# A change to a kernel

A Trainium2 kernel in raw Bass. Each change is traced through the code before it is run; then its result is given, and at the end why.

## The inputs

From the reference program:

~~~python
kernel_name = 'mk_audio_tower_d2_tok_audfeat256_r4_43ecfc'
~~~

The reference program's inputs, by name, type and shape:

~~~text
x: float32 [32, 750, 64]
L0_tok_score_proj: float32 [64, 1]
L0_attn_ln_gamma: float32 [64]
L0_attn_ln_beta: float32 [64]
L0_attn_Wq: float32 [64, 64]
L0_attn_bq: float32 [64]
L0_attn_Wk: float32 [64, 64]
L0_attn_bk: float32 [64]
L0_attn_Wv: float32 [64, 64]
L0_attn_bv: float32 [64]
L0_attn_Wpos: float32 [64, 64]
L0_attn_u_bias: float32 [4, 16]
L0_attn_v_bias: float32 [4, 16]
L0_attn_Wout: float32 [64, 64]
L0_attn_bout: float32 [64]
L0_ffn_gate_w: float32 [64, 8]
L0_ffn_gate_b: float32 [8]
L0_ffn_W1: float32 [8, 64, 128]
L0_ffn_b1: float32 [8, 128]
L0_ffn_W2: float32 [8, 128, 64]
L0_ffn_b2: float32 [8, 64]
L1_attn_x_r: float32 [8, 2048, 64]
L1_attn_y: float32 [8, 2048, 64]
L1_attn_W_in: float32 [64, 64]
L1_attn_b_in: float32 [64]
L1_attn_W_slice: float32 [8, 64]
L1_attn_b_slice: float32 [64]
L1_attn_temperature: float32 [1, 8, 1, 1]
L1_attn_W_q: float32 [8, 8]
L1_attn_b_q: float32 [8]
L1_attn_W_k: float32 [8, 8]
L1_attn_b_k: float32 [8]
L1_attn_W_v: float32 [8, 8]
L1_attn_b_v: float32 [8]
L1_attn_W_out: float32 [64, 64]
L1_attn_b_out: float32 [64]
L1_ffn_hl_w: float32 [4, 16, 64]
L1_ffn_hl_b: float32 [4, 16]
L1_ffn_wq: float32 [4, 4, 16, 16]
L1_ffn_wk: float32 [4, 16, 16]
L1_ffn_wv: float32 [4, 16, 16]
L1_ffn_gate_w: float32 [4, 4, 64]
L1_ffn_gate_b: float32 [4, 4]
L1_ffn_ln_g: float32 [16]
L1_ffn_ln_b: float32 [16]
L1_ffn_fc1_w: float32 [16, 16]
L1_ffn_fc1_b: float32 [16]
L1_ffn_fc2_w: float32 [16, 16]
L1_ffn_fc2_b: float32 [16]
L1_ffn_fnorm_g: float32 [16]
L1_ffn_fnorm_b: float32 [16]
L1_ffn_fgate_w: float32 [4, 64]
~~~

## The kernel

This version passes the check below. Parts that the changes do not touch are left out, as marked.

~~~python
from contextlib import ExitStack
import numpy as np
import concourse.bass as bass
from concourse import mybir
F32 = mybir.dt.float32
BF16 = mybir.dt.bfloat16
ALU = mybir.AluOpType
ACT = mybir.ActivationFunctionType
AX = mybir.AxisListType.X
NB = 32
N_IN = 750
S = N_IN // 2
D = 64
TP = 125
# ... lines 15 to 18 left out
HS, DS, G = 8, 8, 64
PS = HS // 2
DS1 = DS + 1
HE, EE, DH2 = 4, 4, 16
QE = HE * EE
# ... lines 24 to 28 left out
class Pack:
    def __init__(self):
        self.parts, self.at, self.width = [], {}, 0
# ... lines 32 to 72 left out
    last = np.zeros((TP, NT, H0))
# ... lines 74 to 118 left out
def weight_layout(w):
# ... lines 120 to 162 left out
    k.add("b2", np.tile(m["b2"], (3, 1)))
# ... lines 164 to 189 left out
    for n in range(HE):
        rows = slice(n * DH2, (n + 1) * DH2)
        for e in range(EE):
# ... lines 193 to 196 left out
    gw = z(128, EE, HE * EE)
    for n in range(HE):
        for e in range(EE):
            gw[32 * n:32 * n + DH2, e, n * EE:(n + 1) * EE] = l["gate_w"][n, :, e * DH2:(e + 1) * DH2].T
# ... lines 201 to 212 left out
class Tally:
    def __init__(self, sem):
        self.sem, self.base, self.n = sem, 0, 0
# ... lines 216 to 218 left out
    def wait(self, eng):
        eng.wait_ge(self.sem, self.base + self.n)
# ... lines 221 to 223 left out
def wait(eng, sem, value):
    if not isinstance(value, int) or value > 0:
        eng.wait_ge(sem, value)
# ... lines 227 to 245 left out
def alive(b, n):
    return not isinstance(b, int) or 0 <= b < n
class Core:
    def __init__(self, nc, ctx, packs, nb):
        self.nc, self.nb = nc, nb
        fpack, bpack, wpack = packs
        self.sb = lambda name, shape, dt=F32: ctx.enter_context(nc.sbuf_tensor(name, shape, dt))
        self.sem = lambda name: nc.alloc_semaphore(name=name)
        self.fc = self.sb("fconst", [128, fpack.width])
        self.bc = self.sb("bconst", [128, bpack.width], BF16)
        self.wc = self.sb("weights", [128, wpack.width])
        self.F = lambda name: fpack.view(self.fc, name)
        self.B = lambda name: bpack.view(self.bc, name)
        self.W = lambda name: wpack.view(self.wc, name)
        self.bank = ctx.enter_context(nc.psum_tensor("psum", [128, 8, 512], F32))
        self.h = self.sb("h_all", [TP, nb, NT * D])
        self.half = self.sb("minus_half", [TP, 4 * NT])
def score_tokens(k, x_dram, fpack_dram, bpack_dram, wpack_dram, s_dram, t):
    nc, nb = k.nc, k.nb
# ... lines 265 to 274 left out
    with ExitStack() as ctx:
        xs = ctx.enter_context(nc.sbuf_tensor("x_chunks", [TP, 2, chunk, D], F32))
        prod = ctx.enter_context(nc.sbuf_tensor("prod", [TP, chunk, D], F32))
        s_rows = ctx.enter_context(nc.sbuf_tensor("s_rows", [128, 2, TP], F32))
        block = ctx.enter_context(nc.Block())
# ... lines 280 to 295 left out
        def _(dve):
            own = Tally(dve_own)
            nc.vector.memset(k.half[:], -0.5).then_inc(half_set, 1)
            own.link(dve, nc.vector.memset(t.xT[:], 0.0))
            own.up(nc.vector.memset(t.xT[D:D + 2], 1.0))
            own.up(nc.vector.memset(t.xn[:, :, D:], 0.0))
            own.up(nc.vector.memset(t.ctx[:, :, D:], 0.0))
            own.up(nc.vector.memset(t.RW[:], 0.0))
            own.up(nc.vector.memset(t.maxT[:], 0.0))
# ... lines 305 to 356 left out
class SelectAttend:
    def __init__(self, k, ctx):
        nb = k.nb
        sb = lambda name, shape, dt=F32: ctx.enter_context(k.nc.sbuf_tensor(name, shape, dt))
        self.x = sb("x_tokens", [TP, 2, CI, D])
        self.score = sb("score", [TP, nb * CI])
        self.gate = sb("gate", [TP, nb * CI])
        self.s_row = sb("s_row", [TP, 2, N_IN])
        self.s_loc = sb("s_loc", [TP, CI])
        self.xg = sb("x_gated", [TP, CI, D])
        self.counted = sb("counted", [TP, N_IN], BF16)
        self.rank = sb("rank", [TP, CI])
        self.hot = sb("one_hot", [TP, CI, S])
        self.h_new = sb("h_new", [TP, NT * D])
        self.stats = sb("stats", [TP, NT, 6])
        self.mv = sb("mean_var", [TP, NT, 2])
        self.rstd = sb("rstd", [TP, NT])
        self.xn = sb("xn", [TP, NT, 128])
        self.xT = sb("xT", [96, 2, S + 1])
        self.RW = sb("RW", [96, 2, H0 * D])
        self.rot = sb("rot", [128, 4, S])
        self.Q = sb("Q", [128, 2 * H0, 2, S])
        self.K = sb("K", [128, 2, H0, S])
        self.q_tok = sb("q_tok", [TP, NT, D])
        self.v_aug = sb("v_aug", [TP, 2, NT, 128])
        self.v_next = sb("v_next", [TP, 2, NT, D])
        self.qk = sb("qk_next", [TP, NT, D])
        self.s_next = sb("s_next", [TP, NT, H0])
        self.mx = sb("mx", [TP, NT, H0])
        self.neg_max = sb("neg_max", [TP, NT, 96], BF16)
        self.maxT = sb("maxT", [96, 2, S], BF16)
        self.e_next = sb("e_next", [TP, 2, NT * H0])
        self.E = sb("E", [TP, 3, 2, 500])
        self.cT = sb("cT", [128, S])
        self.e_v = sb("e_v", [TP, NT * H0, DH])
        self.den = sb("den", [TP, NT, H0])
        self.ctx = sb("ctx", [TP, NT, 128])
        self.ctxT = sb("ctxT", [96, S])
    def Qb(self, par):
        return self.Q[:, par * H0:(par + 1) * H0]
def select_attend(k, t, x_dram, s_dram):
    nc, nb, F, B, W, bank = k.nc, k.nb, k.F, k.B, k.W, k.bank
    sem = lambda n: k.sem("a_" + n)
    row_loaded, x_loaded, ranked, hot_ready, gathered, h_copied = map(sem, ("row_loaded", "x_loaded", "ranked", "hot", "gathered", "h_copied"))
    var_ready, rstd_ready, xn_ready, x_turned, xT_ready = map(sem, ("var", "rstd", "xn", "x_turned", "xT"))
# ... lines 402 to 404 left out
    m_ready, m_free, e_ready, e_done, pv_done = map(sem, ("m_ready", "m_free", "e_ready", "e_done", "pv_done"))
    neg_ready, neg_turned, maxT_ready, snext_ready, enext_ready = map(sem, ("neg", "neg_turned", "maxT", "snext", "enext"))
    cT_ready, ctx_turned, tok_ready, ctx_ready, ctxT_turned, ctxT_ready, out_ready, out_added = map(
        sem, ("cT", "c_turned", "tok", "ctx", "ctx_turned", "ctxT", "out", "out_added"))
# ... lines 409 to 411 left out
    def k_unit(jt):
        return ((0, TP * jt, 0, TP * (NT - jt)), (1, 0, TP * (NT - jt), TP * (jt + 1)))
# ... lines 414 to 416 left out
    with nc.Block() as block:
# ... lines 418 to 432 left out
        def _(pe):
            def project(b, par):
                xT = t.xT[:, par, :]
# ... lines 436 to 443 left out
                x = xT[:, 0:S]
                full = lambda bk: bank[:, bk, 0:S]
                tile = lambda it: xT[:, it * TP:(it + 1) * TP]
                after = lambda it: xT[:, it * TP + 1:(it + 1) * TP + 1]
# ... lines 448 to 455 left out
            def scores_for_exp(b, par, n):
                jt, hp = pairs[n]
                if n == 0:
                    pe.wait_ge(maxT_ready, b + 1)
                wait(pe, e_done, b * 6 + n)
                for i in range(2):
                    h = 2 * hp + i
                    out = bank[0:TP, 4 + i, :]
                    key = t.K[0:rows(h), par, h, jt * TP:(jt + 1) * TP]
                    for part, q0, c0, cols in k_unit(jt):
                        nc.tensor.matmul(out[:, c0:c0 + cols], key, t.Qb(par)[0:rows(h), h, part, q0:q0 + cols],
                                         start=part == 0, stop=False, skip_group_check=True)
                        nc.tensor.matmul(out[:, c0:c0 + cols], B("pick_head")[:, h, :], t.maxT[:, par, q0:q0 + cols],
                                         start=False, stop=False, skip_group_check=True)
                    nc.tensor.matmul(out[:, 0:TP], B("ident_b")[0:TP, 0:TP], B("m_low_k"),
                                     start=False, stop=False, skip_group_check=True)
                    w = TP if jt == 0 else 2 * TP
                    last = nc.tensor.matmul(out[:, 4 * TP - w:4 * TP], B("ident_b")[0:TP, 0:TP],
                                            B("m_up_k")[:, 2 * TP - w:], start=False, stop=True, skip_group_check=True)
                last.then_inc(e_ready, 1)
            def scores_for_max(b, par, n):
                it, hp = pairs[n]
                if n == 0:
                    pe.wait_ge(Q_rows, (b + 1) * 2)
                    pe.wait_ge(pa_free, b * 5 + 5)
                wait(pe, m_free, b * 6 + n)
                for i in range(2):
                    h = 2 * hp + i
                    out = bank[0:TP, 6 + i, :]
                    for part, j0, c0, cols in q_unit(it):
                        nc.tensor.matmul(out[:, c0:c0 + cols], t.Qb(par)[0:rows(h), h, part, it * TP:(it + 1) * TP],
                                         t.K[0:rows(h), par, h, j0:j0 + cols],
                                         start=part == 0, stop=False, skip_group_check=True)
                    nc.tensor.matmul(out[:, it * TP:(it + 1) * TP], B("ident_b")[0:TP, 0:TP], B("m_low_q"),
                                     start=False, stop=False, skip_group_check=True)
                    w = TP if it == NT - 1 else 2 * TP
                    c0 = TP * (it + 1)
                    last = nc.tensor.matmul(out[:, c0:c0 + w], B("ident_b")[0:TP, 0:TP], B("m_up_q")[:, 0:w],
                                            start=False, stop=True, skip_group_check=True)
                last.then_inc(m_ready, 1)
            def weigh_values(b, par, n):
                jt, hp = pairs[n]
                pe.wait_ge(e_done, b * 6 + n + 1)
                if n == 0:
                    wait(pe, out_added, b)
                for part, q0, c0, cols in k_unit(jt):
                    for i in range(2):
                        h = 2 * hp + i
                        last = nc.tensor.matmul(bank[32 * h:32 * h + 32, 3, q0:q0 + cols],
                                                t.v_aug[:, par, jt, 32 * h:32 * h + 32],
                                                t.E[:, n % 3, i, c0:c0 + cols],
                                                start=(jt == 0 and part == 0), stop=(jt == NT - 1 and part == 1),
                                                skip_group_check=True)
                last.then_inc(pv_done, 1)
            def finish(b):
                pe.wait_ge(cT_ready, b + 1)
                for it in range(NT):
                    last = nc.tensor.transpose(bank[0:TP, 3, it * 128:(it + 1) * 128],
                                               t.cT[:, it * TP:(it + 1) * TP], F("ident"))
                last.then_inc(ctx_turned, 1)
                pe.wait_ge(ctx_ready, b + 1)
                for it in range(NT):
                    last = nc.tensor.transpose(bank[:, 3, it * TP:(it + 1) * TP], t.ctx[:, it, :],
# ... lines 519 to 525 left out
            def turn_max(b):
                pe.wait_ge(neg_ready, b + 1)
                wait(pe, pa_free, b * 5 + 5)
                for it in range(NT):
                    last = nc.tensor.matmul(bank[0:96, 2, it * TP:(it + 1) * TP], t.neg_max[:, it, :],
                                            B("ident_b")[0:TP, 0:TP], start=True, stop=True)
                last.then_inc(neg_turned, 1)
            def gather(b, par):
# ... lines 534 to 542 left out
                for it in range(NT):
                    last = nc.tensor.transpose(bank[:, 0, it * TP:(it + 1) * TP], t.xn[:, it, :],
                                               F("ident")[0:TP, 0:TP])
                last.then_inc(x_turned, 1)
            def step(r, par):
                b1, b2 = r - 1, r - 2
                if alive(b1, nb):
                    if not isinstance(b1, int) or b1 > 0:
                        pe.wait_ge(maxT_ready, b1)
                    project(b1, 1 - par)
                for n in range(6):
                    if alive(b2, nb):
                        scores_for_exp(b2, par, n)
                    if alive(b1, nb):
                        scores_for_max(b1, 1 - par, n)
                    if alive(b2, nb) and n:
                        weigh_values(b2, par, n - 1)
                if alive(b2, nb):
                    weigh_values(b2, par, 5)
                    finish(b2)
                if alive(b1, nb):
                    turn_max(b1)
# ... lines 565 to 568 left out
        def _(dve):
# ... lines 570 to 597 left out
            def negate_max(b):
                dve.wait_ge(m_free, b * 6 + 6)
                own.link(dve, nc.vector.tensor_tensor(t.mx[:], t.mx[:], t.s_next[:], ALU.max))
                wait(dve, neg_turned, b)
                nc.vector.tensor_scalar(t.neg_max[:, :, 0:H0], t.mx[:], -1.0, None, ALU.mult).then_inc(neg_ready, 1)
                dve.wait_ge(neg_ready, b + 1)
# ... lines 604 to 624 left out
            def finish(b, par):
# ... lines 626 to 638 left out
                for it in range(NT):
                    heads = slice(it * H0, (it + 1) * H0)
                    last = nc.vector.tensor_tensor(t.ctx[:, it, 0:D].rearrange("p (h d) -> p h d", h=H0), t.e_v[:, heads, :],
# ... lines 642 to 647 left out
            def receive(b):
# ... lines 649 to 661 left out
                for it in range(NT):
                    last = nc.vector.tensor_scalar(t.xn[:, it, 0:D], t.h_new[:, it * D:(it + 1) * D],
# ... lines 664 to 686 left out
        def _(act):
            def projections(b, par):
                n = b * 5
                wait(act, e_ready, (b - 1) * 6)
                for p in range(2):
                    dst = (t.K[:, par], t.Qb(par))
                    for i in range(2):
                        act.wait_ge(pa_ready, n + 2 * p + i + 1)
                        for h in (2 * p, 2 * p + 1):
                            at = D if h % 2 == 0 else 0
                            src = bank[at:at + 32, 2, 0:S]
                            if i == 0:
                                last = nc.scalar.copy(t.K[at:at + 32, par, h, :], src)
                            else:
                                last = nc.scalar.copy(t.Qb(par)[at:at + 32, h, :, :],
# ... lines 702 to 705 left out
                nc.scalar.copy(flat3(t.v_aug[:, par]), bank[0:TP, 2, 0:NT * 128]).then_inc(pa_free, 1)
            def exponentials(b, n):
                act.wait_ge(e_ready, b * 6 + n + 1)
                wait(act, pv_done, b * 6 + n - 2)
                nc.scalar.activation(t.E[:, n % 3], bank[0:TP, 4:6, 0:4 * TP], ACT.Exp,
                                     scale=float(D) ** -0.5).then_inc(e_done, 1)
            def finish(b):
                act.wait_ge(pv_done, b * 6 + 6)
                wait(act, ctx_turned, b)
                nc.scalar.copy(t.cT[:], bank[:, 3, 0:S]).then_inc(cT_ready, 1)
                act.wait_ge(ctxT_turned, b + 1)
                wait(act, out_ready, b)
                nc.scalar.copy(t.ctxT[0:D, :], bank[0:D, 3, 0:S]).then_inc(ctxT_ready, 1)
            def keep_max(b, par):
                act.wait_ge(neg_turned, b + 1)
                wait(act, e_ready, (b - 1) * 6)
                nc.scalar.copy(t.maxT[:, par, :], bank[0:96, 2, 0:S]).then_inc(maxT_ready, 1)
# ... lines 723 to 726 left out
            def receive(b, par):
                act.wait_ge(x_turned, b + 1)
                wait(act, pv_ready, (b - 1) * 6)
                nc.scalar.activation(t.xT[0:D, par, 0:S], bank[0:D, 0, 0:S], ACT.Identity, bias=W("beta"),
                                     scale=W("gamma")).then_inc(xT_ready, 1)
            def step(r, par):
# ... lines 733 to 735 left out
                if alive(b2, nb):
                    for n in range(6):
                        exponentials(b2, n)
# ... lines 739 to 745 left out
        def _(pool):
            own = Tally(own_pool)
            def rotations(b, par):
                wait(pool, e_ready, (b - 1) * 6)
# ... lines 750 to 763 left out
            def step(r, par):
                if alive(r - 1, nb):
                    rotations(r - 1, 1 - par)
                if alive(r, nb):
# ... lines 768 to 775 stand in the diff
        self.carry = sb("carry", [TP, 1])
        self.h, self.stats, self.mv = sb("h_loc", [TP, NT * D]), sb("stats", [TP, NT, 6]), sb("mean_var", [TP, NT, 2])
        self.rstd, self.xn, self.xT = sb("rstd", [TP, NT]), sb("xn", [TP, NT, 128]), sb("xT", [96, 2, S])
        self.copied, self.summed, self.var, self.root = sem("copied"), sem("summed"), sem("var"), sem("root")
        self.root_own, self.applied, self.turned, self.kept = sem("root_own"), sem("applied"), sem("turned"), sem("kept")
    def clear(self, dve, own):
        nc = self.k.nc
        own.link(dve, nc.vector.memset(self.xT[:], 0.0))
        own.up(nc.vector.memset(self.xT[D:D + 1], 1.0))
        own.up(nc.vector.memset(self.xn[:, :, D:], 0.0))
# ... lines 786 to 790 left out
        for it in range(NT):
# ... lines 792 to 795 left out
        for it in range(NT):
# ... lines 797 to 804 left out
    def apply(self, dve, b):
# ... lines 806 to 809 left out
        for it in range(NT):
            last = nc.vector.tensor_scalar(self.xn[:, it, 0:D], self.h[:, it * D:(it + 1) * D], self.mv[:, it, 0:1],
                                           self.rstd[:, it:it + 1], ALU.subtract, ALU.mult)
        last.then_inc(self.applied, 1)
    def turn(self, pe, b):
# ... lines 815 to 821 stand in the diff
        nc, k = self.k.nc, self.k
# ... lines 823 to 829 stand in the diff
        sb = lambda name, shape, dt=F32: ctx.enter_context(nc.sbuf_tensor("x_" + name, shape, dt))
        sem = lambda n: k.sem("x_" + n)
        norm = Norm(k, ctx, "xn_")
# ... lines 833 to 846 left out
        block = ctx.enter_context(nc.Block())
        @block.tensor
        def _(pe):
            pe.wait_ge(cleared, 1)
            def up(b, par, e):
                n = b * NE + e
                if e == 0:
                    pe.wait_ge(norm.kept, b + 1)
                    pe.wait_ge(cw_kept, b + 1)
                wait(pe, gelu_done, n - 1)
                nc.tensor.matmul(bank[:, 2 + e % 2, 0:S], W("w1")[:, e, :], norm.xT[:, par, :], start=True,
# ... lines 858 to 869 left out
            def gate(b, par):
                pe.wait_ge(norm.kept, b + 1)
                wait(pe, cw_kept, b)
                for it in range(NT):
                    last = nc.tensor.matmul(bank[0:TP, 1, it * NE:(it + 1) * NE], norm.xT[:, par, it * TP:(it + 1) * TP],
# ... lines 875 to 889 left out
                    last = nc.tensor.matmul(bank[0:TP, 7, it * D:(it + 1) * D], partsTf[:, par, cols], W("b2"),
                                            start=False, stop=True, skip_group_check=True)
# ... lines 892 to 910 left out
        def _(act):
# ... lines 912 to 916 left out
            def keep_weights(b, par):
                act.wait_ge(cw_turned, b + 1)
                wait(act, spread, (b - 1) * NE)
                nc.scalar.copy(partsT[0:3 * NE, par, :], bank[0:3 * NE, 1, 0:S])
                wait(act, out_ready, b - 1)
                nc.scalar.copy(partsTf[:, par, :], bank[0:3 * NE, 1, 0:S]).then_inc(cw_kept, 1)
            def step(r, par):
# ... lines 924 to 929 left out
                if alive(b, nb):
                    act.wait_ge(down, b * NE + NE)
                    wait(act, out_ready, b)
                    nc.scalar.copy(yT[:], bank[:, 6, 0:S]).then_inc(y_kept, 1)
# ... lines 934 to 1005 left out
def slices(k):
    nc, nb, F, B, W, bank = k.nc, k.nb, k.F, k.B, k.W, k.bank
    R = HS * DS1
    with ExitStack() as ctx:
        sb = lambda name, shape, dt=F32: ctx.enter_context(nc.sbuf_tensor("s_" + name, shape, dt))
        sem = lambda n: k.sem("s_" + n)
        norm = Norm(k, ctx, "sn_")
        WL, MB, rtemp = sb("WL", [96, HS * G]), sb("MB", [R, R]), sb("rtemp", [96, HS])
        top, neg, maxT = sb("top", [TP, NT * HS]), sb("neg", [TP, NT, 96], BF16), sb("maxT", [96, S], BF16)
        E, ET = sb("E", [TP, NT, HS * G]), sb("ET", [128, 2, PS, S])
# ... lines 1016 to 1022 left out
        t_ready, l_ready, topped, neg_ready, max_turned, max_kept = map(
# ... lines 1024 to 1033 left out
        block = ctx.enter_context(nc.Block())
        tile = lambda v, par, it: v[:, par, it * TP:(it + 1) * TP]
        @block.tensor
        def _(pe):
# ... lines 1038 to 1043 left out
            def logits(b, par):
                pe.wait_ge(norm.kept, b + 1)
                wait(pe, tok_ready, b)
                for it in range(NT):
                    last = nc.tensor.matmul(bank[0:TP, 1, it * D:(it + 1) * D], tile(norm.xT, par, it), W("w_in"),
# ... lines 1049 to 1051 left out
                for it in range(NT):
                    last = nc.tensor.matmul(bank[0:TP, 2 + it, :], tile(norm.xT, par, it), WL[:], start=True,
                                            stop=False, skip_group_check=True)
                    last.then_inc(l_ready, 1)
            def turn_max(b):
                pe.wait_ge(neg_ready, b + 1)
                wait(pe, eT_done, b * PS)
                for it in range(NT):
                    last = nc.tensor.matmul(bank[0:96, 6, it * TP:(it + 1) * TP], neg[:, it, :],
                                            B("ident_b")[0:TP, 0:TP], start=True, stop=True)
                last.then_inc(max_turned, 1)
            def less_max(b):
                pe.wait_ge(max_kept, b + 1)
                for it in range(NT):
                    last = nc.tensor.matmul(bank[0:TP, 2 + it, :], maxT[:, it * TP:(it + 1) * TP], B("pick_slices"),
                                            start=False, stop=True, skip_group_check=True)
                last.then_inc(lm_ready, 1)
            def turned_logits(b, par, p):
                wait(pe, eT_done, b * PS + p - 1)
                cols = slice(p * 128, (p + 1) * 128)
                nc.tensor.matmul(bank[:, 6 + p % 2, 0:S], WL[:, cols], norm.xT[:, par, 0:S], start=True, stop=False,
                                 skip_group_check=True)
                nc.tensor.matmul(bank[:, 6 + p % 2, 0:S], B("pick_slices")[:, cols], maxT[:], start=False, stop=True,
# ... lines 1075 to 1129 left out
            def step(r, par):
# ... lines 1131 to 1136 left out
                if one_:
                    turn_max(b1)
# ... lines 1139 to 1163 left out
        def _(act):
            def keep_max(b):
                act.wait_ge(max_turned, b + 1)
                wait(act, g_ready, b * PS)
                nc.scalar.copy(maxT[:], bank[0:96, 6, 0:S]).then_inc(max_kept, 1)
# ... lines 1169 to 1176 left out
            def keep_projected(b):
                act.wait_ge(kqv_ready, b + 1)
                wait(act, o_ready, b)
                nc.scalar.copy(kq[:], bank[0:R, 5, 0:128])
                nc.scalar.copy(vals[:], bank[:, 5, 128:128 + PS * DS]).then_inc(kq_kept, 1)
# ... lines 1182 to 1188 left out
            def step(r, par):
# ... lines 1190 to 1204 left out
                if two:
                    act.wait_ge(eA_turned, b2 + 1)
                    wait(act, o_ready, b2)
                    nc.scalar.copy(EAT[:], bank[:, 5, :]).then_inc(eAT_kept, 1)
                if alive(r, nb):
                    norm.keep(act, r, par, [(g_ready, (r - 1) * PS)])
                if two:
                    act.wait_ge(att_turned, b2 + 1)
                    wait(act, res_ready, b2)
                    nc.scalar.copy(attT[0:D, :], bank[0:D, 5, 0:S]).then_inc(attT_kept, 1)
            rounds(act, step, 2, own_x[1], nb)
        @block.vector
        def _(dve):
# ... lines 1218 to 1239 left out
            def maxima(b):
                for it in range(NT):
                    dve.wait_ge(l_ready, b * NT + it + 1)
                    wait(dve, neg_ready, b)
# ... lines 1244 to 1248 left out
                nc.vector.tensor_scalar(neg[:, :, 0:HS], top[:].rearrange("p (t h) -> p t h", t=NT), -1.0, None,
                                        ALU.mult).then_inc(neg_ready, 1)
# ... lines 1251 to 1347 left out
def first_heads(k, res):
    nc, W, bank = k.nc, k.W, k.bank
    with ExitStack() as ctx:
        norm = Norm(k, ctx, "f_")
        ready, read, own_dve = k.sem("f_ready"), k.sem("f_read"), k.sem("f_own_dve")
        block = ctx.enter_context(nc.Block())
# ... lines 1354 to 1367 left out
        def _(pe):
            for b in range(HE):
                norm.turn(pe, b)
                pe.wait_ge(norm.kept, b + 1)
                wait(pe, read, b)
                for it in range(NT):
                    last = nc.tensor.matmul(bank[0:TP, 1, it * DH2:(it + 1) * DH2],
                                            norm.xT[:, b % 2, it * TP:(it + 1) * TP],
# ... lines 1376 to 1380 left out
                norm.keep(act, b, b % 2, [(ready, b - 1)])
def query_experts(k, res, qk_dram, out):
# ... lines 1383 to 1388 stand in the diff
    RS = len(q_parts) * DH2
# ... lines 1390 to 1396 stand in the diff
        rest = sb("rest", [128, NP, S])
        Q, K = sb("Q", [RS, 3, QE, S], BF16), sb("K", [RS, 3, HE, S], BF16)
        v_aug, nz = sb("v_aug", [TP, 3, NT, 128]), sb("nz", [128, 3, S])
        top, neg, maxT = sb("top", [TP, NT, QE]), sb("neg", [TP, NT, 96], BF16), sb("maxT", [96, S], BF16)
        E, cT = sb("E", [TP, 4, 512]), sb("cT", [128, EE, S])
        FW = HE * VS + QE
        tok = sb("tok", [TP, NT * EE, FW])
        gsel = sb("gsel", [128, EE, FW])
        rs, gp, gl = sb("rs", [TP, NT * EE, HE]), sb("gp", [TP, NT * EE, QE]), sb("gl", [TP, NT, QE])
        gtop, gex, gsum = sb("gtop", [TP, NT * HE]), sb("gex", [TP, NT * HE, EE]), sb("gsum", [TP, NT * HE])
        wt, wc = sb("wt", [TP, NT, EE, HE]), sb("wc", [TP, NT * EE, D])
# ... lines 1408 to 1415 left out
        folded, set_up, p_ready, nz_ready, nz_done, v_kept = map(sem, ("folded", "set_up", "p", "nz", "nz_done", "v_kept"))
        hi_done, rest_ready, parts_done, parts_stored, stacked = map(sem, ("hi", "rest", "parts", "parts_stored", "stacked"))
        m_ready, m_read, neg_ready, neg_turned, maxT_kept = map(sem, ("m", "m_read", "neg", "neg_turned", "maxT"))
        e_ready, e_done, v_done, c_kept = map(sem, ("e", "e_done", "v_done", "c_kept"))
        sel_ready, sel_read, g_ready, gex_done, sq_ready, sq_done, vs_ready, root_done = map(
# ... lines 1421 to 1423 left out
        fo_ready, fo_turned, foT_kept, fl_ready, fs_ready, fex_done, h_ready, stored = map(
            sem, ("fo", "fo_turned", "foT", "fl", "fs", "fex", "h", "stored"))
# ... lines 1426 to 1432 stand in the diff
        def _(sp):
            rows_of = qk_dram.rearrange("(a d) p i s -> p d a i s", d=DH2)
            keys_of = qk_dram.rearrange("(h a d) p i s -> a p i d h s", a=2, d=DH2)
            def stack(b, par):
# ... lines 1437 to 1439 left out
                wait(sp, e_ready, (b - 2) * NU)
# ... lines 1441 to 1458 left out
        def _(pe):
# ... lines 1460 to 1463 left out
            pe.wait_ge(set_up, 1)
            def project(b, i):
# ... lines 1466 to 1473 stand in the diff
                    nc.tensor.matmul(bank[:, 1, 0:S], WH[:, i, :], x, start=True, stop=True).then_inc(p_ready, 1)
                elif i == NP:
# ... lines 1476 to 1486 left out
            def scores_for_max(b, par, n):
                e, u = divmod(n, UE)
                back, heads, cols = units[u]
                it = NT - 1 - back
                out = bank[0:TP, 6 + n % 2, :]
                wait(pe, m_read, b * NU + n - 1)
                for i, h in enumerate(heads):
                    nc.tensor.matmul(out[:, i * cols:(i + 1) * cols], Q[:, par, h * EE + e, it * TP:(it + 1) * TP],
                                     K[:, par, h, 0:cols], start=i == 0, stop=False, skip_group_check=True)
                mask(out, heads, cols, cols - TP, "m_low_q").then_inc(m_ready, 1)
            def scores_for_exp(b, par, n):
                e, u = divmod(n, UE)
                jt, heads, cols = units[u]
                out = bank[0:TP, 4 + n % 2, :]
                if n == 0:
                    pe.wait_ge(maxT_kept, b + 1)
                wait(pe, e_done, b * NU + n - 1)
                for i, h in enumerate(heads):
                    nc.tensor.matmul(out[:, i * cols:(i + 1) * cols], K[:, par, h, jt * TP:(jt + 1) * TP],
                                     Q[:, par, h * EE + e, jt * TP:S], start=i == 0, stop=False, skip_group_check=True)
                    nc.tensor.matmul(out[:, i * cols:(i + 1) * cols], B("pick_query")[:, h * EE + e, :], maxT[:, jt * TP:S],
                                     start=False, stop=False, skip_group_check=True)
                mask(out, heads, cols, 0, "m_low_k").then_inc(e_ready, 1)
            def weigh_values(b, par, n):
                e, u = divmod(n, UE)
# ... lines 1512 to 1526 stand in the diff
                last.then_inc(neg_turned, 1)
            def tail(b, n):
                if n < NT:
                    if n == 0:
                        pe.wait_ge(c_kept, (b + 1) * EE)
                        wait(pe, fs_ready, b)
                    wait(pe, sel_read, b * NT + n)
                    for e in range(EE):
# ... lines 1535 to 1560 stand in the diff
                                                W("fgate"), start=True, stop=True)
                    last.then_inc(fl_ready, 1)
            def step(r, par):
# ... lines 1564 to 1589 stand in the diff
            def first_part(b, i):
                act.wait_ge(p_ready, b * (NP + 1) + i + 1)
                if i == 0:
                    wait(act, parts_stored, b * 16)
                nc.scalar.copy(parts[:, 0, i, :], bank[:, 1, 0:S]).then_inc(hi_done, 1)
            def keep_values(b, par):
                act.wait_ge(p_ready, (b + 1) * (NP + 1))
                wait(act, v_done, (b - 2) * NU)
                nc.scalar.copy(flat3(v_aug[:, par]), bank[0:TP, 1, 0:NT * 128]).then_inc(v_kept, 1)
            def exponentials(b, n):
                jt, heads, cols = units[n % UE]
                act.wait_ge(e_ready, b * NU + n + 1)
                wait(act, v_done, b * NU + n - 3)
                used = slice(0, len(heads) * cols)
                nc.scalar.activation(E[:, n % 4, used], bank[0:TP, 4 + n % 2, used], ACT.Exp).then_inc(e_done, 1)
            def tail(b, n):
                if n < NT:
                    act.wait_ge(sel_ready, b * NT + n + 1)
                    if n == 0:
                        wait(act, sq_ready, 2 * b)
                    nc.scalar.copy(tok[:, n * EE:(n + 1) * EE, :],
                                   bank[0:TP, 3, 0:EE * FW].rearrange("p (e f) -> p e f", e=EE)).then_inc(sel_read, 1)
# ... lines 1612 to 1639 stand in the diff
                    if alive(r, nb):
                        if m == 2:
                            norm.keep(act, r, 0, [(nz_ready, r)])
                        if m in (4, 6, 8):
# ... lines 1644 to 1653 stand in the diff
            own = Tally(own_dve)
            norm.clear(dve, own)
            for v in (neg, fx, fo, zeros):
# ... lines 1657 to 1666 left out
            own.up(nc.vector.tensor_copy(gsel[:, :, 0:HE * VS], F("sel").rearrange("p (o d) -> p o d", o=1)
                                         .to_broadcast((128, EE, HE * VS))))
# ... lines 1669 to 1672 left out
            own.link(dve, nc.vector.memset(WH[D:D + 1, NP, :].rearrange("p (n d) -> p n d", n=HE)[:, :, DH2:VS], 1.0))
            nc.vector.memset(norm.carry[:], 0.0).then_inc(set_up, 1)
            def maxima(b, n):
                e, u = divmod(n, UE)
                back, heads, cols = units[u]
                it = NT - 1 - back
                dve.wait_ge(m_ready, b * NU + n + 1)
                src = bank[0:TP, 6 + n % 2, 0:len(heads) * cols].rearrange("p (i c) -> p i c", c=cols)
                dst = top[:, it, :].rearrange("p (h e) -> p h e", h=HE)[:, heads[0]:heads[-1] + 1, e]
                nc.vector.tensor_reduce(dst, src, AX, ALU.max).then_inc(m_read, 1)
            def negate_max(b):
                dve.wait_ge(m_read, (b + 1) * NU)
                wait(dve, neg_turned, b)
                nc.vector.tensor_scalar(neg[:, :, 0:QE], top[:], -1.0, None, ALU.mult).then_inc(neg_ready, 1)
            def normalise_start(b, i):
                own.link(dve, nc.vector.tensor_reduce(mean[:], y[:], AX, ALU.add))
                nc.vector.scalar_tensor_tensor(y[:], mean[:].rearrange("p (a o) -> p a o", o=1)
                                               .to_broadcast((TP, NT * HE, DH2)), -1.0 / DH2, y[:],
                                               ALU.mult, ALU.add).then_inc(sq_ready, 1)
# ... lines 1692 to 1701 left out
            def tail(b, par, n):
                if n == 3:
# ... lines 1704 to 1706 left out
                    own.link(dve, nc.vector.tensor_tensor(
                        gp[:].rearrange("p a (h e) -> p a h e", h=HE),
                        tok[:, :, HE * VS:].rearrange("p a (h e) -> p a h e", h=HE),
                        rs[:].rearrange("p a (h o) -> p a h o", o=1).to_broadcast((TP, NT * EE, HE, EE)), ALU.mult))
# ... lines 1711 to 1714 left out
                    nc.vector.tensor_tensor(heads, heads, gtop[:].rearrange("p (a o) -> p a o", o=1)
                                            .to_broadcast((TP, NT * HE, EE)), ALU.subtract).then_inc(g_ready, 1)
                if n == 4:
# ... lines 1718 to 1720 left out
                    own.link(dve, nc.vector.tensor_tensor(gex[:], gex[:], gsum[:].rearrange("p (a o) -> p a o", o=1)
                                                          .to_broadcast((TP, NT * HE, EE)), ALU.mult))
                    own.link(dve, nc.vector.tensor_tensor(wt[:], gex[:].rearrange("p (t h) e -> p t e h", t=NT),
                                                          rs[:].rearrange("p (t e) h -> p t e h", t=NT), ALU.mult))
                    own.link(dve, nc.vector.tensor_tensor(
# ... lines 1726 to 1728 left out
                        .to_broadcast((TP, NT * EE, HE, DH2)), ALU.mult))
                    own.link(dve, nc.vector.tensor_reduce(by_tile(y[:]), wc[:].rearrange("p (t e) f -> p t f e", t=NT),
                                                          AX, ALU.add))
                    own.link(dve, nc.vector.tensor_tensor(by_tile(y[:]), by_tile(y[:]), res[:], ALU.add))
# ... lines 1733 to 1763 stand in the diff
                    own.link(dve, nc.vector.reciprocal(fs[:], fs[:]))
                    own.link(dve, nc.vector.tensor_tensor(l3, l3, fs[:].rearrange("p (t o) -> p t o", o=1)
# ... lines 1766 to 1778 left out
                                        ALU.subtract).then_inc(rest_ready, 1)
            def step(r, par):
# ... lines 1781 to 1790 stand in the diff
                        tail(b3, par, m)
# ... lines 1792 to 1800 stand in the diff
                if alive(b2, nb):
                    keep_context(b2, (par - 2) % 3, EE - 1)
                if alive(b1, nb):
                    negate_max(b1)
# ... lines 1805 to 1811 stand in the diff
            own = Tally(own_pool)
            def other_parts(b, i):
                pool.wait_ge(rest_ready, b * NP + i + 1)
                own.link(pool, nc.gpsimd.tensor_tensor(parts[:, 1, i, :], rest[:, i, :], zeros[:], ALU.add))
                nc.gpsimd.tensor_tensor(parts[:, 2, i, :], rest[:, i, :], parts[:, 1, i, :],
                                        ALU.subtract).then_inc(parts_done, 1)
            def step(r, par):
# ... lines 1819 to 1828 stand in the diff
                    take_root(b, 1)
            def take_root(b, i):
# ... lines 1831 to 1839 left out
def tower(nc, nb, x, fpack, bpack, wpack, packs, s_dram, qk_dram, out):
    with ExitStack() as ctx:
        k = Core(nc, ctx, packs, nb)
# ... lines 1843 to 1866 left out
    nb = x.shape[0]
# ... lines 1868 to 1873 left out
~~~

## The check

Each version is built for the chip and then run in the instruction-level simulator with its race detector on. The run must end, and the outputs must be finite and agree with the reference within bounds. A version can fail by a data race, a semaphore race, a deadlock, NaN or inf, wrong values, a read of memory that it has not written, or a refusal by the build. The simulator fills memory that was never written with NaN and refuses most reads of bytes that still belong to an earlier tile.

## Change 1, to the kernel above

~~~diff
--- before.py
+++ after.py
@@ -768,8 +768,9 @@
                     normalise(r)
             rounds(pool, step, 2, own, nb)
 class Norm:
-    def __init__(self, k, ctx, phase):
+    def __init__(self, k, ctx, phase, bank=0):
         nc = k.nc
+        self.bank = k.bank[:, bank]
         sb = lambda name, shape, dt=F32: ctx.enter_context(nc.sbuf_tensor(phase + name, shape, dt))
         sem = lambda n: k.sem(phase + n)
         self.k = k
@@ -815,7 +816,7 @@
         nc, k = self.k.nc, self.k
         pe.wait_ge(self.applied, b + 1)
         for it in range(NT):
-            last = nc.tensor.transpose(k.bank[:, 0, it * TP:(it + 1) * TP], self.xn[:, it, :],
+            last = nc.tensor.transpose(self.bank[:, it * TP:(it + 1) * TP], self.xn[:, it, :],
                                        k.F("ident")[0:TP, 0:TP])
         last.then_inc(self.turned, 1)
     def keep(self, act, b, par, users):
@@ -823,7 +824,7 @@
         act.wait_ge(self.turned, b + 1)
         for s, value in users:
             wait(act, s, value)
-        nc.scalar.copy(self.xT[0:D, par, :], k.bank[0:D, 0, 0:S]).then_inc(self.kept, 1)
+        nc.scalar.copy(self.xT[0:D, par, :], self.bank[0:D, 0:S]).then_inc(self.kept, 1)
 def experts(k):
     nc, nb, F, B, W, bank = k.nc, k.nb, k.F, k.B, k.W, k.bank
     with ExitStack() as ctx:
@@ -1383,6 +1384,7 @@
     nc, nb, F, B, W, bank = k.nc, k.nb, k.F, k.B, k.W, k.bank
     units = [(0, (h,), 3 * TP) for h in range(HE)] + [(1, (0, 1), 2 * TP), (1, (2, 3), 2 * TP), (2, (0, 1, 2, 3), TP)]
     UE = len(units)
+    LAG = 2
     NU = EE * UE
     NP = 3
     q_parts, k_parts = (0, 0, 1, 0, 1, 2), (0, 1, 0, 2, 1, 0)
@@ -1390,7 +1392,7 @@
     with ExitStack() as ctx:
         sb = lambda name, shape, dt=F32: ctx.enter_context(nc.sbuf_tensor("qe_" + name, shape, dt))
         sem = lambda n: k.sem("q_" + n)
-        norm = Norm(k, ctx, "qn_")
+        norm = Norm(k, ctx, "qn_", 1)
         WH = sb("WH", [96, NP + 1, 128])
         parts = sb("parts", [128, 3, NP, S], BF16)
         zeros = sb("zeros", [128, S])
@@ -1426,7 +1428,7 @@
         own_dve, own_pool = sem("own_dve"), sem("own_pool")
         own_x = [Tally(sem("own" + n)) for n in ("pe", "act", "sp")]
         block = ctx.enter_context(nc.Block())
-        steps = {i * NU // 16: i for i in range(16)}
+        steps = {i * NU // 20: i for i in range(20)}
         def step_behind(n):
             return steps.get(n)
         @block.sync
@@ -1466,8 +1468,6 @@
                 x = norm.xT[:, 0, :]
                 if i == 0:
                     pe.wait_ge(norm.kept, b + 1)
-                    wait(pe, nz_done, b)
-                    wait(pe, maxT_kept, b - 1)
                 elif i <= NP:
                     pe.wait_ge(rest_ready, b * NP + i)
                 if i < NP:
@@ -1512,15 +1512,15 @@
                 jt, heads, cols = units[u]
                 pe.wait_ge(e_done, b * NU + n + 1)
                 if u == 0:
-                    wait(pe, c_kept, b * EE + e)
+                    wait(pe, c_kept, b * EE + e - 1)
                 for i, h in enumerate(heads):
-                    last = nc.tensor.matmul(bank[32 * h:32 * h + 32, 2, jt * TP:S],
+                    last = nc.tensor.matmul(bank[32 * h:32 * h + 32, 2 - 2 * (e % 2), jt * TP:S],
                                             v_aug[:, par, jt, 32 * h:32 * h + 32], E[:, n % 4, i * cols:(i + 1) * cols],
                                             start=jt == 0, stop=jt == NT - 1, skip_group_check=True)
                 last.then_inc(v_done, 1)
-            def turn_max(b, projected):
+            def turn_max(b):
                 pe.wait_ge(neg_ready, b + 1)
-                pe.wait_ge(nz_done, projected)
+                pe.wait_ge(nz_done, min(b + 2, nb) if isinstance(b, int) else b + 2)
                 for it in range(NT):
                     last = nc.tensor.matmul(bank[0:96, 1, it * TP:(it + 1) * TP], neg[:, it, :],
                                             B("ident_b")[0:TP, 0:TP], start=True, stop=True)
@@ -1535,26 +1535,26 @@
                         last = nc.tensor.matmul(bank[0:TP, 3, e * FW:(e + 1) * FW], cT[:, e, n * TP:(n + 1) * TP],
                                                 gsel[:, e, :], start=True, stop=True)
                     last.then_inc(sel_ready, 1)
-                if n == 7:
+                if n == 8:
                     pe.wait_ge(fx_ready, b + 1)
                     for it in range(NT):
                         last = nc.tensor.transpose(bank[:, 3, it * TP:(it + 1) * TP], fx[:, it, :], F("ident")[0:TP, 0:TP])
                     last.then_inc(fx_turned, 1)
-                if n == 8:
+                if n == 9:
                     pe.wait_ge(fxT_kept, b + 1)
                     nc.tensor.matmul(bank[0:D, 3, 0:S], W("fc1"), fxT[:], start=True, stop=True).then_inc(h1_ready, 1)
-                if n == 9:
+                if n == 11:
                     pe.wait_ge(h1T_ready, b + 1)
                     for it in range(NT):
                         last = nc.tensor.matmul(bank[0:TP, 3, it * D:(it + 1) * D], h1T[:, it * TP:(it + 1) * TP],
                                                 W("fc2"), start=True, stop=True)
                     last.then_inc(h2_ready, 1)
-                if n == 12:
+                if n == 16:
                     pe.wait_ge(fo_ready, b + 1)
                     for it in range(NT):
                         last = nc.tensor.transpose(bank[:, 3, it * TP:(it + 1) * TP], fo[:, it, :], F("ident")[0:TP, 0:TP])
                     last.then_inc(fo_turned, 1)
-                if n == 13:
+                if n == 17:
                     pe.wait_ge(foT_kept, b + 1)
                     for it in range(NT):
                         last = nc.tensor.matmul(bank[0:TP, 3, it * HE:(it + 1) * HE], foT[:, it * TP:(it + 1) * TP],
@@ -1564,26 +1564,29 @@
                 b1, b2, b3 = r - 1, r - 2, r - 3
                 if alive(b1, nb):
                     pe.wait_ge(stacked, (b1 + 1) * 32 * len(q_parts))
-                for n in range(NU):
+                for n in range(NU + LAG):
+                    if alive(b1, nb) and n < NU:
+                        scores_for_max(b1, (par - 1) % 3, n)
                     if alive(b2, nb):
-                        scores_for_exp(b2, (par - 2) % 3, n)
-                    if alive(b1, nb):
-                        scores_for_max(b1, (par - 1) % 3, n)
-                    if alive(b2, nb) and n > 1:
-                        weigh_values(b2, (par - 2) % 3, n - 2)
+                        if n == 1:
+                            turn_max(b2)
+                        if n >= LAG:
+                            scores_for_exp(b2, (par - 2) % 3, n - LAG)
+                        if n >= LAG + 2:
+                            weigh_values(b2, (par - 2) % 3, n - LAG - 2)
                     m = step_behind(n)
                     if alive(b3, nb) and m is not None:
                         tail(b3, m)
                     if alive(r, nb):
                         if m == 2:
+                            wait(pe, nz_done, r)
+                            wait(pe, maxT_kept, r - 1)
                             norm.turn(pe, r)
                         if m in (4, 6, 8, 10, 12):
                             project(r, m // 2 - 2)
                 if alive(b2, nb):
                     weigh_values(b2, (par - 2) % 3, NU - 2)
                     weigh_values(b2, (par - 2) % 3, NU - 1)
-                if alive(b1, nb):
-                    turn_max(b1, r + 1 if alive(r, nb) else nb)
             rounds(pe, step, 3, own_x[0], nb, 3)
         @block.scalar
         def _(act):
@@ -1612,28 +1615,33 @@
                 if n == 3:
                     act.wait_ge(g_ready, b + 1)
                     nc.scalar.activation(flat3(gex[:]), flat3(gl[:]), ACT.Exp).then_inc(gex_done, 1)
-                if n in (4, 10):
-                    act.wait_ge(sq_ready, 2 * b + (n == 10) + 1)
+                if n in (4, 12):
+                    act.wait_ge(sq_ready, 2 * b + (n == 12) + 1)
                     nc.scalar.activation(sq[:], y[:], ACT.Square).then_inc(sq_done, 1)
-                if n == 7:
+                if n == 8:
                     act.wait_ge(fx_turned, b + 1)
                     wait(act, h1T_ready, b)
                     nc.scalar.copy(fxT[0:D, :], bank[0:D, 3, 0:S]).then_inc(fxT_kept, 1)
-                if n == 8:
+                if n == 9:
                     act.wait_ge(h1_ready, b + 1)
                     nc.scalar.activation(r1[:], bank[0:D, 3, 0:S], ACT.Relu).then_inc(r1_done, 1)
-                if n == 12:
+                if n == 16:
                     act.wait_ge(fo_turned, b + 1)
                     wait(act, fl_ready, b)
                     nc.scalar.copy(foT[:], bank[0:D, 3, 0:S]).then_inc(foT_kept, 1)
-                if n == 14:
+                if n == 18:
                     act.wait_ge(fs_ready, b + 1)
                     nc.scalar.activation(fl[:], fl[:], ACT.Exp).then_inc(fex_done, 1)
             def step(r, par):
                 b1, b2, b3 = r - 1, r - 2, r - 3
-                for n in range(NU):
+                for n in range(NU + LAG):
                     if alive(b2, nb):
-                        exponentials(b2, n)
+                        if n == 1:
+                            act.wait_ge(neg_turned, b2 + 1)
+                            wait(act, e_ready, b2 * NU)
+                            nc.scalar.copy(maxT[:], bank[0:96, 1, 0:S]).then_inc(maxT_kept, 1)
+                        if n >= LAG:
+                            exponentials(b2, n - LAG)
                     m = step_behind(n)
                     if alive(b3, nb) and m is not None:
                         tail(b3, m)
@@ -1644,10 +1652,6 @@
                             first_part(r, m // 2 - 2)
                         if m == 10:
                             keep_values(r, par)
-                if alive(b1, nb):
-                    act.wait_ge(neg_turned, b1 + 1)
-                    wait(act, e_ready, b1 * NU)
-                    nc.scalar.copy(maxT[:], bank[0:96, 1, 0:S]).then_inc(maxT_kept, 1)
             rounds(act, step, 3, own_x[1], nb, 3)
         @block.vector
         def _(dve):
@@ -1733,31 +1737,31 @@
                     normalise_start(b, 0)
                 if n == 5:
                     normalise_sum(b, 0)
-                if n == 6:
+                if n == 7:
                     normalise_end(b, 0, fx[:, :, 0:D], fx_ready)
-                if n == 9:
+                if n == 10:
                     dve.wait_ge(r1_done, b + 1)
                     wait(dve, h2_ready, b)
                     nc.vector.scalar_tensor_tensor(h1T[0:D, :], fxT[0:D, :], 0.0, r1[:], ALU.not_equal,
                                                    ALU.mult).then_inc(h1T_ready, 1)
-                if n == 10:
+                if n == 12:
                     dve.wait_ge(h2_ready, b + 1)
                     h2 = bank[0:TP, 3, 0:NT * D].rearrange("p (t f) -> p t f", t=NT)
                     own.link(dve, nc.vector.scalar_tensor_tensor(by_tile(y[:]), fx[:, :, 0:D], 0.0, h2, ALU.not_equal, ALU.mult))
                     own.link(dve, nc.vector.tensor_tensor(by_tile(y[:]), by_tile(y[:]), fx[:, :, 0:D], ALU.add))
                     normalise_start(b, 1)
-                if n == 11:
+                if n == 13:
                     normalise_sum(b, 1)
-                if n == 12:
+                if n == 15:
                     normalise_end(b, 1, fo[:, :, 0:D], fo_ready)
-                if n == 14:
+                if n == 18:
                     dve.wait_ge(fl_ready, b + 1)
                     lg = bank[0:TP, 3, 0:NT * HE].rearrange("p (t h) -> p t h", t=NT)
                     own.link(dve, nc.vector.tensor_reduce(fs[:], lg, AX, ALU.max))
                     nc.vector.tensor_tensor(fl[:].rearrange("p (t h) -> p t h", t=NT), lg,
                                             fs[:].rearrange("p (t o) -> p t o", o=1).to_broadcast((TP, NT, HE)),
                                             ALU.subtract).then_inc(fs_ready, 1)
-                if n == 15:
+                if n == 19:
                     dve.wait_ge(fex_done, b + 1)
                     l3 = fl[:].rearrange("p (t h) -> p t h", t=NT)
                     own.link(dve, nc.vector.tensor_reduce(fs[:], l3, AX, ALU.add))
@@ -1781,10 +1785,10 @@
                 b1, b2, b3 = r - 1, r - 2, r - 3
                 if alive(r, nb):
                     norm.start(dve, r)
-                for n in range(NU):
-                    if alive(b1, nb):
+                for n in range(NU + LAG):
+                    if alive(b1, nb) and n < NU:
                         maxima(b1, n)
-                    if alive(b2, nb) and n % UE == 2 and n > UE:
+                    if alive(b2, nb) and n % UE == LAG + 2 and n > UE:
                         keep_context(b2, (par - 2) % 3, n // UE - 1)
                     m = step_behind(n)
                     if alive(b3, nb) and m is not None:
@@ -1792,9 +1796,9 @@
                     if alive(r, nb):
                         if m == 1:
                             norm.apply(dve, r)
-                        if m in (4, 6, 8):
+                        if m in (5, 7, 9):
                             leave_rest(r, m // 2 - 2)
-                        if m == 12:
+                        if m == 13:
                             dve.wait_ge(nz_ready, r + 1)
                             nc.vector.tensor_scalar(nz[:, par, :], bank[:, 1, 0:S], 0.0, None,
                                                     ALU.not_equal).then_inc(nz_done, 1)
@@ -1805,7 +1809,7 @@
             def keep_context(b, par, e):
                 dve.wait_ge(v_done, b * NU + UE * (e + 1))
                 wait(dve, sel_ready, b * NT)
-                nc.vector.tensor_tensor(cT[:, e, :], bank[:, 2, 0:S], nz[:, par, :], ALU.mult).then_inc(c_kept, 1)
+                nc.vector.tensor_tensor(cT[:, e, :], bank[:, 2 - 2 * (e % 2), 0:S], nz[:, par, :], ALU.mult).then_inc(c_kept, 1)
             rounds(dve, step, 3, own, nb, 3)
         @block.gpsimd
         def _(pool):
@@ -1819,10 +1823,10 @@
                 b = r - 3
                 if alive(r, nb):
                     norm.take_root(pool, r)
-                    other_parts(r, 0)
                 if alive(b, nb):
                     take_root(b, 0)
                 if alive(r, nb):
+                    other_parts(r, 0)
                     other_parts(r, 1)
                     other_parts(r, 2)
                 if alive(b, nb):
~~~

### Trace

1. Hunks in order.
   - `Norm.__init__` gains `bank=0` and `self.bank = k.bank[:, bank]`. `turn` and `keep` use that view.
   - `LAG = 2` is new. `query_experts` builds its norm on bank 1.
   - `steps` becomes `{i * NU // 20: i ...}`.
   - `project` loses its waits on `nz_done` and `maxT_kept`.
   - `weigh_values` alternates bank 2 and bank 0 and waits for `c_kept` at `b * EE + e - 1`.
   - `turn_max(b)` waits for `min(b + 2, nb)`.
   - The tail stages on PE, ACT and DVE are renumbered.
   - The PE, ACT and DVE loops run `NU + LAG` trips. `turn_max` and the `maxT` copy move to `n == 1` of the next step.
   - `leave_rest` moves to m 5, 7, 9 and the nz operation to 13. `keep_context` reads the alternating bank.
   - Pool puts `other_parts(r, 0)` after `take_root(b, 0)`.

2. Constants. UE = 4+2+1 = 7 and NU = 28. The keys `i*28//20` are 0,1,2,4,5,7,8,9,11,12,14,15,16,18,19,21,22,23,25,26. All twenty are distinct and below 30, so every m from 0 to 19 occurs once, in order. No tail stage is lost.

3. View legality. `k.bank` is [128, 8, 512], so `k.bank[:, 1]` is a [128, 512] view. Slicing it as `[:, it*TP:(it+1)*TP]` gives the same kind of operand as before. Partial indexing followed by slicing is also the form of `t.Qb(par)[...]`. The transposes end at column 375 of one bank. The other Norms keep bank 0.

4. Loop coverage on PE. `scores_for_max` runs n 0..27. `scores_for_exp(n-2)` runs for n 2..29, which is indices 0..27. `weigh_values(n-4)` runs for n 4..29, indices 0..25, and the two calls after the loop give 26 and 27. ACT `exponentials(n-2)` gives 0..27, and DVE maxima 0..27. `keep_context` fires at n = 11, 18, 25 (n = 4 is excluded by `n > UE`) for e = 0, 1, 2, and after the loop for e = 3. Counts match.

5. Could bank 2 or bank 0 be overwritten before DVE reads it? Slice e last shared its bank with e-2, and count `4b+e-1` means that e-2 was kept. At e=0, 4b-1 covers e=2 of the previous block (bank 2). At e=1, 4b covers the previous e=3 (bank 0). At e=3, 4b+2 covers e=1. For b=0, e=0 the value -1 is skipped by `wait`, correctly. DVE reads through `2 - 2 * (e % 2)`, the same formula, after `v_done >= b*28 + 7(e+1)`. PE on bank 0 beside DVE on bank 2 is two different banks, which the Trainium skill's PSUM page allows.

6. Accumulation bits. `start=jt == 0` occurs once per head per e, on quadrant h, over columns 0:S. The PSUM page says that clears one bank on the written quadrant only, so heads do not disturb one another. Later jt=1,2 add over subsets already written. Bank 0 has no other printed user inside `query_experts`, because the norm moved away.

7. Bank 1 now carries turn_max, norm transposes, three part projections, values and nz. Trip r = 5:
   - n=1, `turn_max(3)`: waits `nz_done >= 5`, so block 4's nz read is over. That read follows `nz_ready`. The waits between project 3 and project 4 are left out and unchanged.
   - n=1, ACT copies `maxT` after `neg_turned >= 4`.
   - n=2, `norm.turn(5)`: waits `nz_done >= 5` and `maxT_kept >= 4`. The latter is exactly block 3's copy, so ACT has finished with bank 1.
   - n=5, `project(5,0)`: waits `norm.kept >= 6`, so ACT has read the transposes.

   The two waits removed from `project` thus stand earlier, before `norm.turn`, on the same queue.

8. Ends of that chain. At r=0 and r=1 both moved waits ask for at most what exists: r=1 wants `nz_done >= 1`, and `maxT_kept >= 0` is skipped. At r=2, `turn_max(0)` wants 2, given in step 1. At r=nb it wants nb. At r=nb+1 the min also gives nb. No `norm.turn` then separates the last two `turn_max` calls, but `scores_for_exp(nb-2, 0)` already waited `maxT_kept >= nb-1`. In the rolled part b is symbolic and `b + 2` equals r. `alive` returns true there, so r must be a real block and nz_done reaches r in the previous step. The text of `rounds` is left out.

9. `neg` and `maxT` lifetimes. `negate_max(b1)` ends step r. PE reads `neg` in step r+1 at n=1, and the next `negate_max` waits `neg_turned >= b`, which is that read. ACT writes `maxT` after `e_ready >= b2*28`, the last reader of the older values. The first new reader waits `maxT_kept >= b2+1`.

10. `E[:, n % 4]`: index k waits `v_done >= 28b+k-3`, so weigh k-4 is done. PE runs exp k and then weigh k-2, so no circular wait arises between `e_done` and `v_done`.

11. Does the start of a step deadlock? PE n=0: max 0, tail(b3,0) needing `c_kept` from the previous step's end. ACT n=0 copies tok. PE n=1: turn_max. ACT n=1: maxT, then tok 1. PE n=2: exp 0, tail 2 (needs sel_read 1 more than two steps back, met), and turn, needing `applied` from DVE m=1. DVE there needs only maxima 0 and 1 and Pool's norm root, first in Pool's step. It progresses.

12. Projection chain: PE m4 → ACT m4 → DVE m5 (`5//2-2 = 0`) → PE m6 waits `rest_ready` 3r+1. DVE m7 gives index 1 for PE m8, and m9 gives index 2 for PE m10. ACT m10 keeps values, PE m12 projects nz and DVE m13 reads. Every producer has a smaller m, or stands in the same m on an engine that does not wait back.

13. Tail chain: DVE m5 sum → Pool root → DVE m7 → PE m8 → ACT m8 → PE m9 → ACT m9 → DVE m10 → PE m11 → DVE m12 → ACT m12 Square → DVE m13 → Pool root → DVE m15 → PE m16 → ACT m16 → PE m17 → DVE m18 → ACT m18 → DVE m19. Each reuse of bank 3 follows the read before it: `fxT_kept` before fc1, `h1T_ready` (after `r1_done`) before fc2, `fo_ready` (after h2 was read) before the fo transposes, `foT_kept` before the gate.

14. Pool order: norm root, root(b,0), parts 0,1,2, root(b,1). Root(b,0) needs DVE m5. Parts need m5, m7, m9, and m7 needs only root(b,0), which now precedes them. Root(b,1) needs m13, after m9. No cycle. The `parts` writes remain behind `rest_ready`. Whether `leave_rest` guards `rest` against Pool's older read is left out and not touched.

15. cT and nz slots. `keep_context(b2,0)` waits `sel_ready >= b*NT`, raised by PE tails at n 0..2, well before n=11. The nz write goes to slot r%3, while contexts read slot (r-2)%3. K, Q and v_aug still have three slots, and the exp and weigh calls of block r-3 still end in step r-1.

16. Weighing. No uncovered access and no wait cycle was found. The riskiest new access is the norm transpose into shared bank 1, closed by `wait(pe, nz_done, r)` and `wait(pe, maxT_kept, r - 1)`. Next is the two-bank context, closed by `b * EE + e - 1`. The forecast is that the version passes; the remaining doubt rests on omitted lines.

Verdict before the run: it passes the check (chance of passing: 90 in 100).

### Result

The version failed with a data race.

~~~text
RaceCondition: Single-core race (core 0)
WRITE(qe_top) without proper synchronization with prior op READ(qe_top) which is DVE instruction #6821, but this WRITE is only synchronized with DVE instructions through #6819.
Prior Instruction I-14855 : DVE TensorScalarPtr wait:S[q_neg_turned]>=R[DVE_tmp_13905] out=[dt.bfloat16@qe_neg_set:[[288, 125], [96, 3], [1, 16]]] in=[dt.float32@qe_top_set:[[48, 125], [1, 48]], -1] op0=AluOpType.mult reverse0=False op1=AluOpType.bypass reverse1=False apply_transpose=False is_tensor_scalar_addr=False is_scalar_tensor_tensor=False is_tensor_tensor_scan=False negate_second_output=False  update:S[q_neg]++1
Current Instruction I-14859 : DVE TensorReduce wait:S[q_m]>=869 out=[dt.float32@qe_top_set+32:[[48, 125], [4, 1]]] in=[dt.float32@psum_set+3072:[[4096, 125], [375, 1], [1, 375]]] op=AluOpType.max axis=AxisListType.X  update:S[q_m_read]++1
~~~

## Trying a fix

The message pairs two DVE instructions on `top`. The prior one is `negate_max`, which reads `top` (#6821) and raises `neg_ready`. The current one is `maxima`, waiting for `q_m` at 869 = 31 * 28 + 1, so block 31, n = 0, in step r = 32 = `nb`. Formerly `turn_max` closed PE's step with a wait on `neg_ready`, so every later `m_ready` followed the read. The change moves `turn_max(b2)` to n = 1, behind `scores_for_max` of n = 0 and 1; those two counts no longer prove it. In earlier steps `norm.start(dve, r)` likely synchronised DVE; at r = 32 it is absent. Step 9 followed `neg` and `maxT`, not `top`. `maxima` must wait for the previous block's `neg_ready`, count b, before its first write. `neg` and `maxT` have their own waits.

~~~diff
--- before.py
+++ after.py
@@ -1681,4 +1681,6 @@
                 back, heads, cols = units[u]
                 it = NT - 1 - back
+                if n == 0:
+                    wait(dve, neg_ready, b)
                 dve.wait_ge(m_ready, b * NU + n + 1)
                 src = bank[0:TP, 6 + n % 2, 0:len(heads) * cols].rearrange("p (i c) -> p i c", c=cols)
~~~

Block b - 1 raises `neg_ready` to b when its read of `top` has completed, so the wait orders every write of block b after it. That increment comes from an earlier DVE instruction that needs only `m_read` and `neg_turned` of older blocks, so no cycle arises; b = 0 skips the wait. The next increment follows this wait on DVE. Another ordering lost in the last two steps, hidden so far, is the remaining risk. A pass is likely. Chance of passing: 88 in 100.

The patched version passed the check.

The run confirms that the `neg_ready` wait closes the race on `top`, and no second fault showed; the patched version was not run on a chip. The patch cures the fault with one wait per block and gives up no part of the change: `scores_for_max` at n = 0 and 1 still precede `turn_max`. That `norm.start` synchronised the earlier steps was a guess at left-out lines.

## Why change 1 failed

The deciding rule comes from the message: queue position alone does not order the two DVE instructions. Before the change the order was passed on through PE, whose `pe.wait_ge(neg_ready, b + 1)` stood ahead of the next step's scores. Harm on a chip is unclear: the Trainium skill's VectorE page measures stale data for a same-engine read after a write, and this pair is a write after a read.

The trace in hindsight. Step 9 fell short. It checked `neg` and `maxT` when `negate_max` and `turn_max` were separated, but not `top`, the operand that `negate_max` reads and `maxima` overwrites. Step 11 came close with "DVE there needs only maxima 0 and 1", asking whether the waits could be met, not what they still proved. So step 16's "No uncovered access and no wait cycle was found" was wrong about the first half.

The printed diff showed it: `scores_for_max(b1, ...)` stands above `if n == 1: turn_max(b2)`, while the removed lines had `turn_max(b1, ...)` after the loop.

Step 11 also misjudged the `sel_read` wait of tail 2. It needs `b * NT + 2`, meaning ACT's copies 0 and 1 of the same block, made earlier in the same step, not "more than two steps back". The wait is still met, so no hang follows.

To carry over. When a wait on one engine is moved behind work that signals a second engine, list every buffer whose reuse on the second engine relied on that signal, including a same-engine read followed by a write. Check the last trips too, where intervening guarded work disappears.
